# A change to a kernel

A Trainium2 kernel in raw Bass. Each change is traced through the code before it is run; then its result is given, and at the end why.

## The inputs

From the reference program:

~~~python
kernel_name = 'mk_sandwich_d4_jaxref_r4_51ba25'
~~~

The reference program's inputs, by name, type and shape:

~~~text
L0_attn_x: float32 [4, 1024, 256]
L0_attn_w_q: float32 [256, 256]
L0_attn_w_k: float32 [256, 256]
L0_attn_w_v: float32 [256, 256]
L0_attn_w_o: float32 [256, 256]
L0_ffn_W: float32 [256, 256]
L0_ffn_b: float32 [256]
L0_ffn_lora_down: float32 [4, 100]
L0_ffn_lora_up: float32 [50, 4]
L0_ffn_down_aux: float32 [100, 256]
L0_ffn_up_aux: float32 [256, 50]
L1_attn_Wq: float32 [256, 256]
L1_attn_bq: float32 [256]
L1_attn_Wk: float32 [256, 32]
L1_attn_bk: float32 [32]
L1_attn_Wv: float32 [256, 32]
L1_attn_bv: float32 [32]
L1_attn_Wo: float32 [256, 256]
L1_attn_bo: float32 [256]
L1_ffn_gate_w: float32 [256, 16]
L1_ffn_gate_b: float32 [16]
L1_ffn_shared_wg: float32 [256, 128]
L1_ffn_shared_wu: float32 [256, 128]
L1_ffn_shared_wd: float32 [128, 256]
L1_ffn_experts_wg: float32 [16, 256, 128]
L1_ffn_experts_wu: float32 [16, 256, 128]
L1_ffn_experts_wd: float32 [16, 128, 256]
L2_attn_in_proj_w: float32 [1024, 256]
L2_attn_conv_w: float32 [512, 1, 4]
L2_attn_conv_b: float32 [512]
L2_attn_x_proj_w: float32 [96, 512]
L2_attn_dt_proj_w: float32 [512, 64]
L2_attn_dt_proj_b: float32 [512]
L2_attn_A_log: float32 [512, 16]
L2_attn_D: float32 [512]
L2_attn_out_proj_w: float32 [256, 512]
L2_ffn_w1_w: float32 [1024, 256]
L2_ffn_w1_s: float32 [1024]
L2_ffn_w2_w: float32 [1024, 256]
L2_ffn_w2_s: float32 [1024]
L2_ffn_h1_w: float32 [1024, 1024]
L2_ffn_h1_s: float32 [1024]
L2_ffn_h2_w: float32 [1024, 1024]
L2_ffn_h2_s: float32 [1024]
L2_ffn_w3_w: float32 [256, 1024]
L2_ffn_w3_s: float32 [256]
L3_attn_Wq: float32 [256, 256]
L3_attn_Wk: float32 [256, 256]
L3_attn_Wv: float32 [256, 256]
L3_attn_Wo: float32 [256, 256]
L3_attn_rel_emb: float32 [32, 16]
L3_ffn_W1: float32 [1024, 256]
L3_ffn_b1: float32 [1024]
L3_ffn_W2: float32 [256, 1024]
L3_ffn_b2: float32 [256]
~~~

## The kernel

This version passes the check below. Parts that the changes do not touch are left out, as marked.

~~~python
from contextlib import ExitStack
import numpy as np
import concourse.bass as bass
from concourse import mybir
F32 = mybir.dt.float32
BF16 = mybir.dt.bfloat16
I32 = mybir.dt.int32
U32 = mybir.dt.uint32
ALU = mybir.AluOpType
ACT = mybir.ActivationFunctionType
AX = mybir.AxisListType.X
P = 128
BATCH, SEQ, D = 4, 1024, 256
TOKENS = BATCH * SEQ
TILES = TOKENS // P
KC = D // P
BT = 4
TB = BT * P
NB = TILES // BT
SEQ_TILES = SEQ // P
HEADS, HD = 16, 16
SPLIT = 6
STACK = SPLIT * HD
LN_EPS = 1e-5
def wait(eng, sem, value):
    if not isinstance(value, int) or value > 0:
        eng.wait_ge(sem, value)
# ... lines 28 to 45 left out
class Scope:
# ... lines 47 to 49 left out
    def sb(self, name, shape, dt=F32):
        return self.ctx.enter_context(self.nc.sbuf_tensor(f"{self.name}_{name}", shape, dt))
    def sem(self, name):
        self.sems.append(self.nc.alloc_semaphore(f"{self.name}_{name}"))
        return self.sems[-1]
    def release(self):
        for sem in self.sems:
# ... lines 57 to 60 left out
        self.chip, self.nc = chip, chip.nc
# ... lines 62 to 88 left out
class PreNorm:
    def __init__(self, chip, s, source=None, turned=False):
        self.chip, self.nc, self.source, self.spread = chip, chip.nc, source, turned
        self.rows = s.sb("pre_rows", [P, BT, D])
# ... lines 93 to 95 left out
        self.turned = s.sem("turned")
# ... lines 97 to 103 left out
    def apply(self, v, n, rows_used=None):
        wait(v, self.turned, n)
# ... lines 106 to 116 left out
    def tensor(self, pe, n):
# ... lines 118 to 125 left out
        last.then_inc(self.turned, 1)
    def scalar(self, act, n, parity, used, count):
        wait(act, self.turned, n + 1)
        wait(act, used, count)
        self.nc.scalar.copy(self.xt[:, parity], self.chip.psum[:, 0:KC, :]).then_inc(self.xt_ready, 1)
class PostNorm:
    def __init__(self, chip, s, bank, source=None, banks=()):
        self.chip, self.nc = chip, chip.nc
# ... lines 134 to 138 left out
        self.rows = s.sb("post_rows", [P, BT, D])
        self.rows_ready = s.sem("post_rows_ready")
        self.added = s.sem("added")
    def vector(self, v, n, parity=0):
        self.statistics(v, parity)
        self.apply(v, n, parity)
    def statistics(self, v, parity=0):
        self.norm.statistics(v, lambda k: self.outs[parity][:, k, :])
    def apply(self, v, n, parity=0):
# ... lines 148 to 150 left out
    def gpsimd(self, g, n, x=None):
# ... lines 152 to 154 left out
        self.nc.gpsimd.tensor_tensor(x, x, self.rows[:], ALU.add).then_inc(self.added, 1)
# ... lines 156 to 159 left out
        loaded, cleared = s.sem("loaded"), s.sem("cleared")
# ... lines 161 to 184 left out
def projection(chip, name, weight, bias=None, source=None, lora=None, turned=False):
    nc = chip.nc
    with ExitStack() as ctx:
# ... lines 188 to 191 left out
        loaded, weight_ready = s.sem("loaded"), s.sem("weight_ready")
# ... lines 193 to 201 left out
        loads = 1 + (bias is not None) + (4 if lora else 0)
        block = ctx.enter_context(nc.Block())
        @block.sync
        def _(sp):
            sp.dma_start(w[:], weight.rearrange("(c p) n -> p c n", p=P)).then_inc(loaded, 16)
            if bias is not None:
                sp.dma_start(b[:], bias).then_inc(loaded, 16)
# ... lines 209 to 212 left out
        def _(pe):
            pre.tensor(pe, 0)
            pe.wait_ge(loaded, 16 * loads)
# ... lines 216 to 227 left out
            def step(n, parity, last_block=False):
                wait(pe, pre.xt_ready, n + 1)
                wait(pe, post.rows_ready, n - 1)
                for k in range(BT):
                    if k == BT // 2 and not last_block:
                        pre.tensor(pe, n + 1)
                    o = post.outs[parity][:, k, :]
                    for c in range(KC):
                        last = nc.tensor.matmul(o, pre.xt[:, parity, c, k * P:(k + 1) * P], w[:, c, :],
                                                start=(c == 0), stop=(c == KC - 1 and bias is None))
                    if bias is not None:
                        last = nc.tensor.matmul(o, chip.ones[0:1, :], b[:], start=False, stop=True)
                last.then_inc(projected, 1)
            paired(pe, NB, lambda n, par: step(n, par, isinstance(n, int) and n == NB - 1))
        @block.vector
        def _(v):
            pre.vector(v, 0)
            if lora:
# ... lines 246 to 248 left out
                v.wait_ge(loaded, 16 * loads)
                v.wait_ge(small_done, 3)
                nc.vector.tensor_tensor(w[:], w[:], chip.psum[:, 6:8, 0:D], ALU.add).then_inc(weight_ready, 1)
            pre.vector(v, 1)
            def step(n, parity):
                more = not (isinstance(n, int) and n >= NB - 2)
                if more:
                    pre.statistics(v, n + 2)
                wait(v, projected, n + 1)
                post.statistics(v, parity)
                if more:
                    pre.apply(v, n + 2)
                post.apply(v, n, parity)
            paired(v, NB, step)
        @block.gpsimd
        def _(g):
            pre.gpsimd(g, 0)
            pre.gpsimd(g, 1)
            def step(n, parity):
                if not (isinstance(n, int) and n >= NB - 2):
                    pre.gpsimd(g, n + 2)
                mine = None
                if turned:
                    mine = chip.x[:].rearrange("p (t h) d -> p t h d", h=2)[:, bass.ds((n - parity) * 2, BT), parity, :]
                post.gpsimd(g, n, mine)
# ... lines 274 to 278 left out
            def step(n, parity):
                if not (isinstance(n, int) and n >= NB - 2):
                    pre.scalar(act, n + 2, parity, projected, n + 1)
            paired(act, NB, step)
class Parts:
# ... lines 284 to 286 left out
        self.parts = s.sb(name + "_parts", [P, 3, width], BF16)
    def vector(self, v, value, p=P):
        nc, rest, parts = self.nc, self.rest, self.parts
# ... lines 290 to 296 left out
def attention_inputs(chip, name, wq, wk, wv, scratch, v_sb, rope=None, scale=1.0):
    nc = chip.nc
    with ExitStack() as ctx:
# ... lines 300 to 303 left out
        loaded = s.sem("loaded")
        q_done, k_done, v_done = s.sem("q_done"), s.sem("k_done"), s.sem("v_done")
        used = [s.sem("q_used"), s.sem("k_used")]
# ... lines 307 to 317 left out
        def _(sp):
# ... lines 319 to 323 left out
            def step(n, parity):
                for j in range(2):
                    wait(sp, cut[j], n + 1)
                    for part in range(3):
                        rows = scratch[j, part, :, bass.ds(n * TB, TB)]
                        for c in range(KC):
                            to = rows.rearrange("(h c e) t -> c h e t", c=KC, e=HD // KC)[c] if rope else \
                                rows[c * P:(c + 1) * P, :]
                            sp.dma_start(to, qk[j].parts[:, part, c * TB:(c + 1) * TB]).then_inc(stored[j], 16)
# ... lines 333 to 336 left out
        def _(pe):
            pre.tensor(pe, 0)
            pe.wait_ge(loaded, 16 * (5 if rope else 3))
            def step(n, parity):
                wait(pe, pre.xt_ready, n + 1)
                xt = pre.xt[:, parity]
                for j, done in ((0, q_done), (1, k_done)):
                    wait(pe, used[j], n)
# ... lines 345 to 349 left out
                if not (isinstance(n, int) and n == NB - 1):
# ... lines 351 to 359 left out
        def _(act):
            pre.scalar(act, 0, 0, v_done, 0)
            pre.scalar(act, 1, 1, v_done, 0)
            def step(n, parity):
                wait(act, v_done, n + 1)
                nc.scalar.copy(v_sb[:, bass.ds(n * BT, BT), :, 0:HD],
                               v_bank.rearrange("p k (h d) -> p k h d", d=HD)).then_inc(v_used, 1)
                if not (isinstance(n, int) and n >= NB - 2):
                    pre.scalar(act, n + 2, parity, v_done, n + 1)
            paired(act, NB, step)
        @block.gpsimd
        def _(g):
            nc.gpsimd.memset(v_sb[:, :, :, HD:HD + 1], 1.0)
            pre.gpsimd(g, 0)
            def step(n, parity):
                if not (isinstance(n, int) and n == NB - 1):
                    pre.gpsimd(g, n + 1)
            paired(g, NB, step)
        @block.vector
        def _(v):
            pre.vector(v, 0)
            if rope:
                v.wait_ge(loaded, 80)
            def step(n, parity):
                if not (isinstance(n, int) and n == NB - 1):
                    pre.vector(v, n + 1)
                for j, done in ((0, q_done), (1, k_done)):
                    wait(v, done, n + 1)
                    if rope:
                        cs, sn = (t[:, parity * TB:(parity + 1) * TB] for t in (cos, sin))
                        re, im = banks[j][:, 0, :], banks[j][:, 1, :]
                        for o, (x1, y1, x2, y2, op) in enumerate(((re, cs, im, sn, ALU.subtract),
                                                                  (re, sn, im, cs, ALU.add))):
                            nc.vector.tensor_tensor(a[:], x1, y1, ALU.mult)
                            last = nc.vector.tensor_tensor(b[:], x2, y2, ALU.mult)
                            if o:
                                last.then_inc(used[j], 1)
                            v.drain()
                            nc.vector.tensor_tensor(turned_qk[:, o, :], a[:], b[:], op)
                            v.drain()
                    else:
                        nc.vector.tensor_scalar(turned_qk[:], banks[j], scale if j == 0 else 1.0, None,
                                                ALU.mult).then_inc(used[j], 1)
                        v.drain()
                    wait(v, stored[j], n * 96)
                    qk[j].vector(v, turned_qk[:].rearrange("p c t -> p (c t)")).then_inc(cut[j], 1)
            paired(v, NB, step)
def attention_core(chip, name, scratch, v_sb, y, scale, bias=None):
    nc = chip.nc
    items = HEADS * BATCH
    QT = SEQ_TILES
# ... lines 411 to 421 stand in the diff
        k_st = [s.sb(f"k_st{i}", [P, SEQ], BF16) for i in range(SLOTS)]
# ... lines 423 to 430 stand in the diff
        ones_ready = s.sem("ones_ready")
        s1_ready, s1_used = s.sem("s1_ready"), s.sem("s1_used")
# ... lines 433 to 451 stand in the diff
        S2_BANK = [slot % 3 for slot in range(15)] + [1]
        S2_LAST = [4, 2, 4] + [3] * 12 + [2]
        block = ctx.enter_context(nc.Block())
        def near(t):
            first = SEQ - (t + 1) * P - REACH
            lo = max(0, first)
            return lo, min(SEQ, first + NEAR), lo - first
        def pieces(t, half):
            lo, hi = half * 512, (half + 1) * 512
            if not bias:
                return [(1, lo, hi)]
            n0, n1, _ = near(t)
            cuts = [(0, lo, min(hi, n0)), (2, max(lo, n1), hi), (1, max(lo, n0), min(hi, n1))]
            return [c for c in cuts if c[1] < c[2]]
        def source(j, parts, head, batch):
            first, stride, count = parts
            part = D * TOKENS
            base = (j * 3 + first) * part + batch * SEQ
            return bass.AP(tensor=scratch.tensor, offset=base + head * HD * TOKENS,
                           ap=[[stride * part, count], [TOKENS, HD], [1, SEQ]])
        def columns(row, lo, hi):
            if not bias:
                return row[:, lo:hi]
            end = SEQ - 1 - hi
            return row[:, SEQ - 1 - lo:end if end >= 0 else None:-1]
        def moving(stack, rows, half):
# ... lines 478 to 507 stand in the diff
                head = head_of(it, b)
                if not isinstance(it, int) or it >= SLOTS:
                    wait(sp, s2_ready, (it - SLOTS + 1) * 2 * QT)
                for j, stack, groups in ((0, q_st[b], ((0, 1, 3), (0, 1, 2), (0, 1, 1))),
                                         (1, k_st[b], ((0, 0, 3), (1, 0, 2), (2, 0, 1)))):
                    row = 0
                    for g in groups:
# ... lines 515 to 562 stand in the diff
                if slot == 0:
                    wait(pe, row_ready, 64 * (item + 1))
# ... lines 565 to 582 stand in the diff
                if kt == 0:
                    wait(pe, v_ready, item + 1)
                    wait(pe, out_turned, item)
                    wait(pe, s2_used, (item + 1) * 2 * QT)
                for q in range(4):
                    last = nc.tensor.matmul(outT[q * 32:(q + 1) * 32, :], vs[b % 2][:, kt, :],
                                            probs[b % 2][:, kt, q * QUARTER:(q + 1) * QUARTER],
                                            start=(kt == 0), stop=(kt == QT - 1))
                if kt == QT - 1:
                    pe.drain()
                    pe.sem_inc(pv_done, 1)
            def step(it, m, passes):
                late = None
                for slot in range(16):
                    if late:
                        pass1(*late)
                    if "2" in passes:
                        pass2(it, m, slot // 2, slot % 2)
# ... lines 601 to 607 stand in the diff
            steps(pe, step)
        @block.vector
        def _(v):
            for i in range(SLOTS):
                last = nc.vector.memset(k_st[i][STACK:STACK + 2, :], 1.0)
# ... lines 613 to 721 stand in the diff
            def exponential(item, b, t, half):
                slot = 2 * t + half
                scores = s2[S2_BANK[slot]]
                if slot == 0:
                    wait(act, pv_done, item - 1)
                wait(act, s2_ready, item * 2 * QT + slot + 1)
                for kind, c0, c1 in pieces(t, half):
                    add = {} if kind == 1 else {"bias": far_now[b % 2][:, 2 - kind:3 - kind]}
                    last = nc.scalar.activation(columns(probs[b % 2][:, t, :], c0, c1),
                                                scores[:, c0 - half * 512:c1 - half * 512],
                                                ACT.Exp, scale=scale, **add)
                last.then_inc(s2_used, 1)
            def step(it, m, passes):
                for slot in range(16):
                    if "2" in passes:
                        exponential(it, m, slot // 2, slot % 2)
            steps(act, step)
def bias_tables(chip, name, rel_emb, onehot, tables, far):
    nc = chip.nc
    buckets = rel_emb.shape[0]
    with ExitStack() as ctx:
        s = Scope(nc, ctx, name)
        emb, hot = s.sb("emb", [buckets, HEADS]), s.sb("hot", [buckets, 4 * SEQ])
        ends = s.sb("ends", [buckets, 2, P])
        vals = s.sb("vals", [HEADS, 4 * SEQ])
        loaded, made, copied, stored = s.sem("loaded"), s.sem("made"), s.sem("copied"), s.sem("stored")
        spread, far_made = s.sem("spread"), s.sem("far_made")
        block = ctx.enter_context(nc.Block())
        @block.sync
        def _(sp):
            sp.dma_start(emb[:], rel_emb).then_inc(loaded, 16)
            sp.dma_start(hot[:], onehot).then_inc(loaded, 16)
            sp.wait_ge(copied, 1)
            sp.dma_start(tables.rearrange("j h i -> h j i"), vals[:].rearrange("h (j i) -> h j i", j=2))\
                .then_inc(stored, 16)
            sp.wait_ge(stored, 16)
# ... lines 758 to 770 left out
        def _(v):
            v.wait_ge(loaded, 32)
            for i, at in enumerate((2 * SEQ - 2, 0)):
                last = nc.vector.tensor_copy(ends[:, i, :], hot[:, at:at + 1].to_broadcast([buckets, P]))
            last.then_inc(spread, 1)
            nc.vector.memset(far[:, :, 1:2], 0.0)
# ... lines 777 to 779 left out
            for i in range(2):
                nc.vector.tensor_copy(far[:, :, 2 * i], chip.psum[:, i, 0:HEADS])
def ternary_mlp(chip, name, w1, b1, w2, b2):
# ... lines 783 to 786 left out
    with ExitStack() as ctx:
# ... lines 788 to 794 left out
        loaded, summed, totals, ternary = s.sem("loaded"), s.sem("summed"), s.sem("totals"), s.sem("ternary")
# ... lines 796 to 830 left out
        def _(v):
            pre.vector(v, 0)
            v.wait_ge(loaded, 64)
            for i, w in enumerate((wa, wb)):
                last = nc.vector.tensor_reduce(out=sums[:, i:i + 1], in_=w[:].rearrange("p a b -> p (a b)"),
                                               axis=AX, op=ALU.add, apply_absolute_value=True)
# ... lines 837 to 854 left out
            def step(n, parity):
                if not (isinstance(n, int) and n == NB - 1):
                    pre.vector(v, n + 1)
                wait(v, projected, n + 1)
                post.vector(v, n)
# ... lines 860 to 863 left out
            def step(n, parity):
                if not (isinstance(n, int) and n == NB - 1):
                    pre.gpsimd(g, n + 1)
                post.gpsimd(g, n)
            paired(g, NB, step)
        @block.scalar
        def _(act):
            pre.scalar(act, 0, 0, projected, 0)
            act.wait_ge(loaded, 64)
            def step(n, parity):
                wait(act, projected, n)
                for j in range(HT):
                    wait(act, hid_ready, n * HT + j + 1)
                    nc.scalar.activation(h[:, j, :], chip.psum[:, 4 + j % 4, :], ACT.Gelu,
                                         bias=bias1[:, j:j + 1]).then_inc(hid_used, 1)
                if not (isinstance(n, int) and n == NB - 1):
                    pre.scalar(act, n + 1, 1 - parity, hid_ready, (n + 1) * HT)
            paired(act, NB, step)
def mixture(chip, name, gate_w, gate_b, w_up, wd, iota_row):
# ... lines 883 to 886 left out
    with ExitStack() as ctx:
# ... lines 888 to 903 left out
        loaded, loaded_w = s.sem("loaded"), s.sem("loaded_w")
# ... lines 905 to 957 left out
            def step(n, parity):
                wait(act, scored, n + 1)
                nc.scalar.activation(sigmoid[:], logits, ACT.Sigmoid).then_inc(score_ready, 1)
                for e in range(E):
                    p = (e + parity) % 2
                    wait(act, pair_ready, n * E + e + 1)
                    wait(act, h_ready, n * E + e - 1)
                    nc.scalar.activation(gate[:, p, :], chip.psum[:, 4 + 2 * p, :], ACT.Silu).then_inc(gate_ready, 1)
                    if e == 6 and not (isinstance(n, int) and n == NB - 1):
                        pre.scalar(act, n + 1, 1 - parity, out_ready, n * E)
            paired(act, NB, step)
        @block.vector
        def _(v):
# ... lines 971 to 997 left out
            def step(n, parity):
# ... lines 999 to 1005 left out
                def gather(e):
                    wait(v, out_ready, n * E + e + 1)
                    if e == 0:
                        nc.vector.tensor_tensor(acc[:], out, pre.rows[:], ALU.add).then_inc(out_used, 1)
# ... lines 1010 to 1029 left out
            def step(n, parity):
                if not (isinstance(n, int) and n == NB - 1):
                    pre.gpsimd(g, n + 1)
                post.gpsimd(g, n)
            paired(g, NB, step)
def windowed_inputs(chip, name, w_in, b_in, k_bias, v_bias, scratch, k_scratch, v_scratch, window):
    nc = chip.nc
    KV = k_scratch.shape[1]
    half, padded, v_rows = window // 2, SEQ + window, v_scratch.shape[1]
    with ExitStack() as ctx:
# ... lines 1040 to 1046 left out
        loaded, zeroed = s.sem("loaded"), s.sem("zeroed")
        q_done, kv_done, q_used, k_used = s.sem("q_done"), s.sem("kv_done"), s.sem("q_used"), s.sem("k_used")
        v_ready, q_cut, k_cut = s.sem("v_ready"), s.sem("q_cut"), s.sem("k_cut")
# ... lines 1050 to 1056 left out
        def _(sp):
# ... lines 1058 to 1063 left out
            for b in range(BATCH):
                for at in (0, half + SEQ):
                    for part in range(3):
                        sp.dma_start(k_scratch[part, :, b, at:at + half], zb[0:KV, 0:half]).then_inc(ends_stored, 16)
# ... lines 1068 to 1072 left out
            def step(n, parity):
                wait(sp, q_cut, n + 1)
                for part in range(3):
                    for c in range(KC):
                        sp.dma_start(scratch[0, part, c * P:(c + 1) * P, bass.ds(n * TB, TB)],
                                     q_parts.parts[:, part, c * TB:(c + 1) * TB]).then_inc(q_stored, 16)
                wait(sp, k_cut, n + 1)
                b = n // 2 if isinstance(n, int) else (n - parity) // 2
                at = half + parity * TB
                for part in range(3):
                    sp.dma_start(k_scratch[part, :, b, at:at + TB] if isinstance(b, int) else
                                 k_scratch[part, :, bass.ds(b, 1), at:at + TB],
                                 k_parts.parts[0:KV, part, :]).then_inc(k_stored, 16)
                wait(sp, v_ready, n + 1)
# ... lines 1087 to 1099 left out
            def step(n, parity):
                if not (isinstance(n, int) and n == NB - 1):
                    pre.gpsimd(g, n + 1)
            paired(g, NB, step)
        @block.tensor
        def _(pe):
            pre.tensor(pe, 0)
            pe.wait_ge(loaded, 64)
            def step(n, parity):
# ... lines 1109 to 1119 left out
                wait(pe, v_ready, n)
# ... lines 1121 to 1130 left out
        def _(act):
            pre.scalar(act, 0, 0, kv_done, 0)
            pre.scalar(act, 1, 1, kv_done, 0)
            def step(n, parity):
                wait(act, kv_done, n + 1)
                if not (isinstance(n, int) and n < 2):
                    pairs = n // 2 if isinstance(n, int) else (n - parity) // 2
                    wait(act, v_stored[parity], 16 * pairs)
                nc.scalar.copy(v_f[:, parity], v_bank).then_inc(v_ready, 1)
                if not (isinstance(n, int) and n >= NB - 2):
                    pre.scalar(act, n + 2, parity, kv_done, n + 1)
            paired(act, NB, step)
        @block.vector
        def _(v):
            pre.vector(v, 0)
            v.wait_ge(loaded, 64)
            def step(n, parity):
                if not (isinstance(n, int) and n == NB - 1):
                    pre.vector(v, n + 1)
                v.drain()
                wait(v, q_done, n + 1)
                for c in range(KC):
                    last = nc.vector.tensor_scalar(q_f[:, c, :], q_bank[:, c, :], bq[:, c:c + 1], None, ALU.add)
                last.then_inc(q_used, 1)
                v.drain()
                wait(v, q_stored, n * 96)
                q_parts.vector(v, q_f[:].rearrange("p c t -> p (c t)")).then_inc(q_cut, 1)
                wait(v, kv_done, n + 1)
                nc.vector.tensor_scalar(k_f[:], k_bank, bk[:], None, ALU.add).then_inc(k_used, 1)
                v.drain()
                wait(v, k_stored, n * 48)
                k_parts.vector(v, k_f[:], KV).then_inc(k_cut, 1)
            paired(v, NB, step)
def windowed_core(chip, name, scratch, k_scratch, v_scratch, y, window, band_mask):
    nc = chip.nc
    KV = k_scratch.shape[1]
    GROUPS = KV // HD
# ... lines 1168 to 1171 left out
    with ExitStack() as ctx:
        s = Scope(nc, ctx, name)
        q_st = [s.sb(f"q_st{i}", [P, SEQ], BF16) for i in range(BATCH)]
        k_st = s.sb("k_st", [P, GROUPS, BATCH, padded], BF16)
        v_sb = s.sb("v", [P, BATCH, CH, KV])
        mask = s.sb("mask", [P, KEYS], BF16)
        probs = [s.sb(f"probs{i}", [P, BT, KEYS]) for i in range(2)]
        near, rest = [s.sb(f"near{i}", [P, BT, P]) for i in range(2)], [s.sb(f"rest{i}", [P, BT, P]) for i in range(2)]
        negmax, sums, inv = s.sb("negmax", [P, 2, BT]), s.sb("sums", [P, 4, BT]), s.sb("inv", [P, BT])
        loaded = s.sem("loaded")
        stacked = [s.sem(f"stacked{i}") for i in range(BATCH)]
        scored, max_ready, exp_ready = s.sem("scored"), s.sem("max_ready"), s.sem("exp_ready")
        turned, near_ready, rest_ready = s.sem("turned"), s.sem("near_ready"), s.sem("rest_ready")
        pv_done, pv_used = s.sem("pv_done"), s.sem("pv_used")
# ... lines 1186 to 1193 left out
        def place(n, m):
            head = n // 8 if isinstance(n, int) else (n - m) // 8
# ... lines 1196 to 1205 left out
        def _(sp):
            sp.dma_start(mask[:], band_mask).then_inc(loaded, 16)
            sp.dma_start(v_sb[:], v_scratch.rearrange("b (c p) d -> p b c d", p=P)).then_inc(loaded, 16)
            part = KV * BATCH * padded
            for g in range(GROUPS):
                row = 0
                for first, count in ((0, 3), (1, 2), (2, 1)):
                    sp.dma_start(k_st[row:row + count * HD, g].rearrange("p b t -> p (b t)"),
                                 bass.AP(tensor=k_scratch.tensor,
                                         offset=k_scratch.offset + first * part + g * HD * BATCH * padded,
# ... lines 1216 to 1218 left out
            def load(head, b, first=False):
                if not first:
                    wait(sp, scored, 8 * (head - 1) + 2 * b + 2)
                row = 0
                for count in (3, 2, 1):
                    src = bass.AP(tensor=scratch.tensor, offset=head * HD * TOKENS + b * SEQ,
                                  ap=[[D * TOKENS, count], [TOKENS, HD], [1, SEQ]])
                    sp.dma_start(q_st[b][row:row + count * HD, :], src).then_inc(stacked[b], 16)
                    row += count * HD
# ... lines 1228 to 1233 left out
        def _(pe):
            pe.wait_ge(loaded, 16 * (2 + 3 * GROUPS))
            def step(n, m):
                known = isinstance(n, int)
                if not known or n + 1 < UNITS:
                    head, b, half, par = place(n + 1, (m + 1) % 8)
                    if half == 0:
                        wait(pe, stacked[b], 48 * (head + 1))
# ... lines 1242 to 1255 left out
                if not known or 1 <= n <= UNITS:
# ... lines 1257 to 1267 left out
                    pe.sem_inc(pv_done, 1)
                if not known or 0 <= n < UNITS:
# ... lines 1270 to 1276 left out
                    last.then_inc(turned, 1)
            steps(pe, step)
        @block.vector
        def _(v):
            def step(n, m):
                known = isinstance(n, int)
                if not known or n + 1 < UNITS:
                    par = (m + 1) % 2
                    wait(v, scored, n + 2)
                    nc.vector.tensor_reduce(out=negmax[:, par, :], in_=score[par][:, :, 0:KEYS], axis=AX,
                                            op=ALU.max, negate=True).then_inc(max_ready, 1)
                if not known or n >= 2:
                    head, b, half, par = place(n - 2, (m + 6) % 8)
# ... lines 1290 to 1295 left out
                    mine = slice(g * HD, (g + 1) * HD) if isinstance(g, int) else bass.ds(g * HD, HD)
# ... lines 1297 to 1300 left out
                if not known or 1 <= n <= UNITS:
                    wait(v, pv_done, n)
# ... lines 1303 to 1311 left out
        def _(act):
            def step(n, m):
                known = isinstance(n, int)
                if not known or n + 1 < UNITS:
# ... lines 1316 to 1319 left out
                    for k in range(BT):
                        last = nc.scalar.activation(probs[par][:, k, :], score[par][:, k, 0:KEYS], ACT.Exp,
                                                    bias=negmax[:, par, k:k + 1],
                                                    accum_out=sums[:, (m + 1) % 4, k:k + 1])
# ... lines 1324 to 1330 left out
class ScaledNorm(Norm):
# ... lines 1332 to 1343 left out
    def scalar(self, act, n, rows, out):
        act.wait_ge(self.rstd_ready, n + 1)
        for k in range(BT):
            last = self.nc.scalar.activation(out(k), rows(k), ACT.Identity, scale=self.rstd[:, k:k + 1],
                                             bias=self.shift[:, k:k + 1])
        return last
def scan_and_mlp(chip, name, a, m):
# ... lines 1351 to 1360 left out
    LOADS = UNITS // 2
    WR, BR, DR, CR, LB = 4, 4, 4, 4, 4
    DA, H = 4, 6
    with ExitStack() as ctx:
# ... lines 1365 to 1378 left out
        rows, xt, xtl = s.sb("rows", [P, BT, D]), s.sb("xt", [P, KC, TB]), s.sb("xtl", [P, KC, TB])
# ... lines 1380 to 1388 left out
        loaded, decay_ready, decay_exp = s.sem("loaded"), s.sem("decay_ready"), s.sem("decay_exp")
# ... lines 1390 to 1508 left out
        def _(g):
            nc.gpsimd.memset(xc[:, :, 0:TAPS - 1], 0.0)
            pre.gpsimd(g, 0)
            def unit_product(n, k):
                st, mt, m2 = unit(k)
                load = n * LOADS + k // 2
# ... lines 1515 to 1555 left out
        def _(pe):
            def turn(src, c, group):
                bank = bank_for(pe, group)
                for k in range(BT):
                    last = nc.tensor.transpose(banks[:, bank, k * P:(k + 1) * P],
                                               src[:, k, c * P:(c + 1) * P], chip.ident[:])
                last.then_inc(filled[bank], 1)
# ... lines 1563 to 1599 left out
            def mlp_out(b, i):
                bank = bank_for(pe, f"out{b}.{i}")
                wo = [weight_for(pe, b, HT // 2 + 2 * HT + j) for j in range(2)]
                for k in range(2):
                    t = 2 * i + k
                    for j in range(HT):
                        moved(pe, f"hid{b}.{HT + j}")
                        at = (j % 4) * D
# ... lines 1608 to 1610 left out
            def pair(b, j):
                w = weight_for(pe, b, j // 2)
                for i, kind in enumerate(("gate", "up")):
                    bank = bank_for(pe, f"{kind}{b}.{j}")
                    for c in range(KC):
                        moved(pe, f"turn_l{b}.{c}")
                        at = ((j % 2 * 2 + i) * KC + c) * P
# ... lines 1618 to 1903 left out
def build(nc, a, out):
    with ExitStack() as ctx:
        chip = Chip(nc, ctx)
        load_tokens(chip, a["x"])
        scratch = nc.dram_tensor("qk_parts", (2, 3, D, TOKENS), BF16).ap()
# ... lines 1909 to 1920 left out
        if "L1_attn" in PHASES:
            window = 64
            padded = SEQ + window
            k_scratch = nc.dram_tensor("k_parts", (3, 2 * HD, BATCH, padded), BF16).ap()
# ... lines 1925 to 1987 left out
    last = w3.reshape(2, HT // 2, P, D).transpose(0, 2, 1, 3).reshape(2, P, -1)
# ... lines 1989 to 2000 left out
    far = 8 + (np.log(np.maximum(n, 1).astype(np.float32) / np.float32(8)) / np.float32(np.log(16.0))
               * np.float32(8)).astype(np.int32)
# ... lines 2003 to 2014 left out
~~~

## The check

Each version is built for the chip and then run in the instruction-level simulator with its race detector on. The run must end, and the outputs must be finite and agree with the reference within bounds. A version can fail by a data race, a semaphore race, a deadlock, NaN or inf, wrong values, a read of memory that it has not written, or a refusal by the build. The simulator fills memory that was never written with NaN and refuses most reads of bytes that still belong to an earlier tile.

## Change 1, to the kernel above

~~~diff
--- before.py
+++ after.py
@@ -411,11 +411,13 @@
     SLOTS = BATCH
     REACH = 92
     NEAR = P + 2 * REACH
+    WIDTH = SEQ + (QT - 1) * P
     LOW = -3e38
     QUARTER = SEQ // 4
     KINDS = 3
     BLOCK = 32
     NEXT = 4
+    PERIOD = 2 * BATCH if bias else BATCH
     with ExitStack() as ctx:
         s = Scope(nc, ctx, name)
         q_st = [s.sb(f"q_st{i}", [P, SEQ], BF16) for i in range(SLOTS)]
@@ -423,8 +425,10 @@
         probs = [s.sb(f"probs{i}", [P, QT, SEQ]) for i in range(2)]
         vs = [s.sb(f"vs{i}", [P, QT, BLOCK]) for i in range(2)]
         turned = [s.sb(f"turned{i}", [P, QT, BLOCK]) for i in range(2)]
+        peak = s.sb("peak", [P, 2, QT])
         rsum = [s.sb(f"rsum{i}", [P, QT, 1]) for i in range(2)]
-        negmax = s.sb("negmax", [P, QT])
+        minus = s.sb("minus", [P, QT, 1])
+        zero = s.sb("zero", [P, QT])
         nm = s.sb("nm", [P, BLOCK], BF16)
         nm_rows = [s.sb(f"nm_rows{i}", [P, BLOCK], BF16) for i in range(2)]
         stacked = [s.sem(f"stacked{i}") for i in range(SLOTS)]
@@ -433,19 +437,20 @@
         s2_ready, s2_used = s.sem("s2_ready"), s.sem("s2_used")
         row_turned, row_ready = s.sem("row_turned"), s.sem("row_ready")
         v_ready = s.sem("v_ready")
-        pv_done, out_turned, sum_ready, normed = s.sem("pv_done"), s.sem("out_turned"), s.sem("sum_ready"), s.sem("normed")
+        pv_done, out_turned, normed = s.sem("pv_done"), s.sem("out_turned"), s.sem("normed")
+        nm_high, nm_ready, v_zeroed = s.sem("nm_high"), s.sem("nm_ready"), s.sem("v_zeroed")
+        inverted, negated, s1_seen = s.sem("inverted"), s.sem("negated"), s.sem("s1_seen")
         if bias:
-            band = s.sb("band", [P, 2, 2, NEAR])
-            band_now = s.sb("band_now", [P, NEAR])
+            table = s.sb("table", [P, 2, WIDTH])
+            band = s.sb("band", [P, 2, NEAR])
             far = bias[2]
             far_now = [s.sb(f"far_now{i}", [P, KINDS]) for i in range(2)]
-            parts = s.sb("parts", [P, QT, KINDS])
-            band_ready = s.sem("band_ready")
+            negmax = s.sb("negmax", [P, QT])
+            band_ready = [s.sem(f"band_ready{i}") for i in range(2)]
             band_used = s.sem("band_used")
             band_parts = s.sb("band_parts", [P, 2, 3, NEAR], BF16)
             band_rest = s.sb("band_rest", [P, NEAR])
-            cut_now = s.sb("cut_now", [P, 3, NEAR], BF16)
-            band_cut = s.sem("band_cut")
+            band_cut, cut_step = s.sem("band_cut"), s.sem("cut_step")
         s1 = [chip.psum[:, 2 * i:2 * i + 2, :].rearrange("p b t -> p (b t)") for i in range(2)]
         s2 = [chip.psum[:, i, :] for i in (4, 5, 7)]
         outT = chip.psum[:, 6, 0:QUARTER]
@@ -478,30 +483,31 @@
             return columns(stack[0:rows, :], half * 512, (half + 1) * 512)
         PV_SLOTS = (2, 6, 10, 14)
         def steps(eng, step):
-            step(-2, 2, "b")
-            step(-1, 3, "ab")
+            step(-2, PERIOD - 2, "b")
+            step(-1, PERIOD - 1, "ab")
             step(0, 0, "ab2ln")
             step(1, 1, "ab23l")
             for m in range(2, 5):
-                step(m, m % 4, "ab23ln")
-            with eng.Fori(1, items // 4 - 3) as i:
-                for m in range(1, 5):
-                    step(4 * i + m, m % 4, "ab23ln")
+                step(m, m % PERIOD, "ab23ln")
+            with eng.Fori(0, (items - 16) // PERIOD) as i:
+                for m in range(5, 5 + PERIOD):
+                    step(PERIOD * i + m, m % PERIOD, "ab23ln")
             for m in range(items - 11, items - 3):
-                step(m, m % 4, "ab23l")
-            step(items - 3, 1, "ab23")
-            step(items - 2, 2, "a23")
-            step(items - 1, 3, "23")
+                step(m, m % PERIOD, "ab23ln" if m == items - 9 else "ab23l")
+            step(items - 3, (items - 3) % PERIOD, "ab23")
+            step(items - 2, (items - 2) % PERIOD, "a23")
+            step(items - 1, (items - 1) % PERIOD, "23")
             step(items, 0, "3")
         def head_of(it, b):
-            return it // BATCH if isinstance(it, int) else (it - b) // BATCH
-        def parity_of(head):
-            return head % 2 if isinstance(head, int) else bass.ds(head % 2, 1)
+            return it // BATCH if isinstance(it, int) else (it - b % BATCH) // BATCH
+        def loads(it, b):
+            head = head_of(it, b)
+            return 32 * (head // 2 + 1 if isinstance(head, int) else (head - b // BATCH) // 2 + 1)
         def tile(it, m, slot, passes):
             if slot % 2 or ("b" if slot >= NEXT else "a") not in passes:
                 return None
             ahead = 2 if slot >= NEXT else 1
-            return it + ahead, (m + ahead) % 4, (slot - NEXT) // 2 % QT
+            return it + ahead, (m + ahead) % PERIOD, (slot - NEXT) // 2 % QT
         @block.sync
         def _(sp):
             def load(it, b):
@@ -515,48 +521,49 @@
                         sp.dma_start(stack[row:row + g[2] * HD, :], source(j, g, head, b))\
                             .then_inc(stacked[b], 16)
                         row += g[2] * HD
-            def load_band(head):
-                parity, at = head % 2, head * 2 * SEQ
+            def load_bias(head, parity):
+                at = head * 2 * SEQ
                 if not isinstance(head, int):
-                    parity, at, loaded = bass.ds(sp.snap(parity), 1), sp.snap(at), sp.snap(32 * head)
-                    sp.wait_ge(band_ready, loaded)
-                    sp.wait_ge(band_used, loaded)
-                elif head:
-                    sp.wait_ge(band_ready, 32 * head)
-                    wait(sp, band_used, 32 * (head if head >= 2 else 0))
-                for j in range(2):
-                    rows = bias[1 - j]
-                    sp.dma_start(band[:, parity, j, :],
-                                 bass.AP(tensor=rows.tensor, offset=rows.offset + SEQ - P - REACH + at,
-                                         ap=[[1, P], [1, NEAR]])).then_inc(band_ready, 16)
+                    at, used = sp.snap(at), sp.snap(32 * head - 32)
+                    sp.wait_ge(s1_used, used)
+                    sp.wait_ge(band_used, used)
+                elif head >= 2:
+                    sp.wait_ge(s1_used, 32 * (head - 1))
+                    sp.wait_ge(band_used, 32 * (head - 1))
+                sp.dma_start(table[:, parity, :],
+                             bass.AP(tensor=bias[1].tensor, offset=bias[1].offset + at,
+                                     ap=[[1, P], [1, WIDTH]])).then_inc(band_ready[parity], 16)
+                sp.dma_start(band[:, parity, :],
+                             bass.AP(tensor=bias[0].tensor, offset=bias[0].offset + SEQ - P - REACH + at,
+                                     ap=[[1, P], [1, NEAR]])).then_inc(band_ready[parity], 16)
             if bias:
-                load_band(0)
+                load_bias(0, 0)
             for b in range(3):
                 load(b, b)
             if bias:
-                load_band(1)
+                load_bias(1, 1)
             def step(it, m, passes):
                 if "l" in passes:
-                    load(it + 3, (m + 3) % 4)
+                    load(it + 3, (m + 3) % BATCH)
                 if "a" in passes:
                     wait(sp, row_turned, it + 2)
-                    rows = q_st[(m + 1) % 4][STACK:STACK + 2, :].rearrange("a (t q r) -> a t q r", q=4, r=BLOCK)
+                    rows = q_st[(m + 1) % BATCH][STACK:STACK + 2, :].rearrange("a (t q r) -> a t q r", q=4, r=BLOCK)
                     for q in range(4):
                         sp.dma_start(rows[:, :, q, :], nm_rows[(m + 1) % 2][q * BLOCK:q * BLOCK + 2 * QT, :])\
                             .then_inc(row_ready, 16)
-                if bias and m == 0 and "n" in passes:
-                    load_band(head_of(it, 0) + 2)
+                if bias and m % BATCH == 3 and "n" in passes:
+                    load_bias(head_of(it, m) + 2, m // BATCH)
             steps(sp, step)
         @block.tensor
         def _(pe):
             def pass1(item, b, t):
                 if t == 0:
-                    wait(pe, stacked[b], 96 * (head_of(item, b) + 1))
+                    wait(pe, stacked[b % BATCH], 96 * (head_of(item, b) + 1))
                 wait(pe, s1_used, item * QT + t - 1)
                 for half in range(2):
                     last = nc.tensor.matmul(s1[t % 2][:, half * 512:(half + 1) * 512],
-                                            q_st[b][0:STACK, t * P:(t + 1) * P],
-                                            moving(k_st[b], STACK, half), start=True, stop=True)
+                                            q_st[b % BATCH][0:STACK, t * P:(t + 1) * P],
+                                            moving(k_st[b % BATCH], STACK, half), start=True, stop=True)
                 last.then_inc(s1_ready, 1)
             def pass2(item, b, t, half):
                 slot = 2 * t + half
@@ -565,18 +572,18 @@
                     wait(pe, ones_ready, 1)
                 near_ones = [c for c in pieces(t, half) if bias and c[0] == 1]
                 head = head_of(item, b)
-                if near_ones and b == 0:
+                if near_ones and b % BATCH == 0:
                     wait(pe, band_cut, head + 1)
                 wait(pe, s2_used, item * 2 * QT + slot - S2_LAST[slot] + 1)
                 scores = s2[S2_BANK[slot]]
-                last = nc.tensor.matmul(scores, k_st[b][0:STACK + 2, t * P:(t + 1) * P],
-                                        moving(q_st[b], STACK + 2, half), start=True, stop=not near_ones)
+                last = nc.tensor.matmul(scores, k_st[b % BATCH][0:STACK + 2, t * P:(t + 1) * P],
+                                        moving(q_st[b % BATCH], STACK + 2, half), start=True, stop=not near_ones)
                 for _, c0, c1 in near_ones:
                     lo, _, at = near(t)
                     at += c0 - lo
                     for part in range(3):
                         last = nc.tensor.matmul(scores[:, c0 - half * 512:c1 - half * 512], chip.identb[:],
-                                                band_parts[:, parity_of(head), part, at:at + c1 - c0],
+                                                band_parts[:, b // BATCH, part, at:at + c1 - c0],
                                                 start=False, stop=(part == 2))
                 last.then_inc(s2_ready, 1)
             def pass3(item, b, kt):
@@ -601,7 +608,7 @@
                     job, late = tile(it, m, slot, passes), None
                     if slot in PV_SLOTS and "3" in passes:
                         for kt in range(2):
-                            pass3(it - 1, (m + 3) % 4, 2 * PV_SLOTS.index(slot) + kt)
+                            pass3(it - 1, (m - 1) % PERIOD, 2 * PV_SLOTS.index(slot) + kt)
                         late = job
                     elif job:
                         pass1(*job)
@@ -613,109 +620,102 @@
             last.then_inc(ones_ready, 1)
             nc.vector.memset(nm[:], 0.0)
             v.drain()
-            if bias:
-                nc.vector.memset(parts[:], LOW)
-                v.drain()
-                v.sem_inc(band_used, 32)
-            def band_at(item, b, j, lo, width):
-                head = head_of(item, b)
-                return band[:, head % 2 if isinstance(head, int) else bass.ds(head % 2, 1), j, lo:lo + width]
+            v.sem_inc(v_zeroed, 1)
             def maximum(item, b, t):
                 if t == 0:
-                    v.drain()
-                    if bias and b == 0:
-                        wait(v, band_ready, 32 * (head_of(item, b) + 1))
-                        mine = band_at(item, b, 0, 0, NEAR)
-                        nc.vector.tensor_copy(band_now[:], mine)
-                        v.drain()
+                    wait(v, nm_ready, item - 1)
+                    if bias and b % BATCH == 0:
+                        wait(v, band_ready[b // BATCH], loads(item, b))
                 wait(v, s1_ready, item * QT + t + 1)
                 if not bias:
-                    nc.vector.tensor_reduce(out=negmax[:, t:t + 1], in_=s1[t % 2], axis=AX, op=ALU.max,
+                    nc.vector.tensor_reduce(out=peak[:, b % 2, t:t + 1], in_=s1[t % 2], axis=AX, op=ALU.max,
                                             negate=True).then_inc(s1_used, 1)
                     return
-                lo, hi, at = near(t)
-                for kind, c0, c1 in ((0, 0, lo), (2, hi, SEQ)):
-                    if c0 < c1:
-                        nc.vector.tensor_reduce(out=parts[:, t, kind:kind + 1], in_=s1[t % 2][:, c0:c1], axis=AX,
-                                                op=ALU.max)
-                nc.vector.tensor_tensor_reduce(out=s1[t % 2][:, lo:hi], in0=s1[t % 2][:, lo:hi],
-                                               in1=band_now[:, at:at + hi - lo], scale=1.0, scalar=LOW,
-                                               op0=ALU.add, op1=ALU.max, accum_out=parts[:, t, 1:2])\
+                rows = table[:, b // BATCH, t * P:t * P + SEQ]
+                v.sem_inc(s1_seen, 1)
+                nc.vector.tensor_tensor_reduce(out=s1[t % 2], in0=s1[t % 2], in1=rows, scale=1.0, scalar=LOW,
+                                               op0=ALU.add, op1=ALU.max, accum_out=peak[:, b % 2, t:t + 1])\
                     .then_inc(s1_used, 1)
-            def cut_band(item, b):
-                head = head_of(item, b)
-                mine = band_at(item, b, 1, 0, NEAR)
-                v.drain()
-                nc.vector.tensor_copy(cut_now[:, 0], mine)
-                v.drain()
-                nc.vector.tensor_tensor(band_rest[:], mine, cut_now[:, 0], ALU.subtract)
-                v.drain()
-                v.sem_inc(band_used, 32)
-                nc.vector.tensor_copy(cut_now[:, 1], band_rest[:])
-                v.drain()
-                nc.vector.tensor_tensor(cut_now[:, 2], band_rest[:], cut_now[:, 1], ALU.subtract)
-                v.drain()
-                wait(v, s2_ready, (item - BATCH) * 2 * QT)
-                nc.vector.tensor_copy(band_parts[:, parity_of(head)], cut_now[:]).then_inc(band_cut, 1)
-            def cut_maximum(item, b):
-                v.drain()
-                if bias:
-                    head = head_of(item, b)
-                    mine = far[:, head:head + 1, :] if isinstance(head, int) else far[:, bass.ds(head, 1), :]
-                    nc.vector.tensor_tensor(parts[:], parts[:], mine.to_broadcast([P, QT, KINDS]),
-                                            ALU.add)
-                    v.drain()
-                    nc.vector.tensor_reduce(out=negmax[:], in_=parts[:], axis=AX, op=ALU.max, negate=True)
-                    v.drain()
-                    nc.vector.memset(parts[:, 0:1, 2:3], LOW)
-                    nc.vector.memset(parts[:, QT - 1:QT, 0:1], LOW)
-                    wait(v, s2_used, (item - 1) * 2 * QT)
-                nc.vector.tensor_copy(nm[:, 0:QT], negmax[:])
-                if bias:
-                    nc.vector.tensor_copy(far_now[b % 2][:].unsqueeze(1), mine)
-                v.drain()
-                nc.vector.tensor_tensor(nm[:, QT:2 * QT], negmax[:], nm[:, 0:QT], ALU.subtract)
-                v.drain()
+            def turn_maximum(item, b):
+                wait(v, nm_ready, item + 1)
                 wait(v, row_ready, 64 * (item - 1))
                 nc.vector.transpose(nm_rows[b % 2][:], nm[:]).then_inc(row_turned, 1)
             def turn(item, b):
                 wait(v, pv_done, item + 1)
                 wait(v, normed, item - 1)
                 nc.vector.transpose(turned[b % 2][:].rearrange("p g d -> p (g d)"), outT).then_inc(out_turned, 1)
-                v.drain()
-                nc.vector.reciprocal(rsum[b % 2][:], turned[b % 2][:, :, HD:HD + 1]).then_inc(sum_ready, 1)
             def step(it, m, passes):
                 for slot in range(16):
-                    if bias and m == 3 and slot == 9 and "a" in passes:
-                        cut_band(it + 1, 0)
-                    if slot == NEXT and "a" in passes:
-                        cut_maximum(it + 1, (m + 1) % 4)
+                    if slot == 2 * NEXT and "a" in passes:
+                        turn_maximum(it + 1, (m + 1) % PERIOD)
                     job = tile(it, m, slot, passes)
                     if job:
                         maximum(*job)
                     if slot == 15 and "3" in passes:
-                        turn(it - 1, (m + 3) % 4)
+                        turn(it - 1, (m - 1) % PERIOD)
             steps(v, step)
         @block.gpsimd
         def _(g):
             for t in vs:
                 nc.gpsimd.memset(t[:], 0.0)
+            nc.gpsimd.memset(minus[:], -1.0)
+            nc.gpsimd.memset(zero[:], 0.0)
             g.drain()
+            g.wait_ge(v_zeroed, 1)
             def copy_v(item, b):
                 h = head_of(item, b)
                 wait(g, pv_done, item - 1)
-                nc.gpsimd.tensor_copy(vs[b % 2][:, :, 0:HD + 1], v_sb[:, b * QT:(b + 1) * QT, h, :]).then_inc(v_ready, 1)
+                nc.gpsimd.tensor_copy(vs[b % 2][:, :, 0:HD + 1], v_sb[:, b % BATCH * QT:(b % BATCH + 1) * QT, h, :]).then_inc(v_ready, 1)
             def normalise(item, b):
                 head = head_of(item, b)
-                wait(g, sum_ready, item + 1)
-                rows = y[:, b * QT:(b + 1) * QT, bass.ds(head * HD, HD)]
+                wait(g, out_turned, item + 1)
+                wait(g, normed, item - 1)
+                rows = y[:, b % BATCH * QT:(b % BATCH + 1) * QT, bass.ds(head * HD, HD)]
+                nc.gpsimd.tensor_tensor(rsum[b % 2][:], turned[b % 2][:, :, HD:HD + 1], minus[:], ALU.pow).then_inc(inverted, 1)
+                wait(g, inverted, item + 1)
                 nc.gpsimd.tensor_tensor(rows, turned[b % 2][:, :, 0:HD], rsum[b % 2][:].to_broadcast([P, QT, HD]),
                                         ALU.mult).then_inc(normed, 1)
+            def cut_maximum(item, b):
+                wait(g, s1_used, (item + 1) * QT)
+                wait(g, row_turned, item)
+                mine = peak[:, b % 2, :]
+                if bias:
+                    head = head_of(item, b)
+                    wait(g, s2_used, (item - 1) * 2 * QT)
+                    nc.gpsimd.tensor_tensor(negmax[:], mine, minus[:, :, 0], ALU.mult).then_inc(negated, 1)
+                    nc.gpsimd.tensor_copy(far_now[b % 2][:].unsqueeze(1),
+                                          far[:, head:head + 1, :] if isinstance(head, int) else far[:, bass.ds(head, 1), :])
+                    mine = negmax[:]
+                    wait(g, negated, item + 1)
+                nc.gpsimd.tensor_tensor(nm[:, 0:QT], mine, zero[:], ALU.add).then_inc(nm_high, 1)
+                wait(g, nm_high, item + 1)
+                nc.gpsimd.tensor_tensor(nm[:, QT:2 * QT], mine, nm[:, 0:QT], ALU.subtract).then_inc(nm_ready, 1)
+            def cut_band(item, b):
+                head = head_of(item, b)
+                wait(g, band_ready[b // BATCH], loads(item, b))
+                wait(g, s2_ready, (item - BATCH) * 2 * QT)
+                mine = band[:, b // BATCH, :]
+                high, middle, low = (band_parts[:, b // BATCH, i] for i in range(3))
+                none = zero[:, 0:1].to_broadcast([P, NEAR])
+                nc.gpsimd.tensor_tensor(high, mine, none, ALU.add).then_inc(cut_step, 1)
+                wait(g, cut_step, 3 * head + 1)
+                nc.gpsimd.tensor_tensor(band_rest[:], mine, high, ALU.subtract).then_inc(cut_step, 1)
+                wait(g, cut_step, 3 * head + 2)
+                g.sem_inc(band_used, 32)
+                nc.gpsimd.tensor_tensor(middle, band_rest[:], none, ALU.add).then_inc(cut_step, 1)
+                wait(g, cut_step, 3 * head + 3)
+                nc.gpsimd.tensor_tensor(low, band_rest[:], middle, ALU.subtract).then_inc(band_cut, 1)
             def step(it, m, passes):
                 if "2" in passes:
                     copy_v(it, m)
-                if "3" in passes:
-                    normalise(it - 1, (m + 3) % 4)
+                if "3" in passes and not (isinstance(it, int) and it < 2):
+                    normalise(it - 2, (m - 2) % PERIOD)
+                if isinstance(it, int) and it == items:
+                    normalise(it - 1, (m - 1) % PERIOD)
+                if "a" in passes:
+                    cut_maximum(it + 1, (m + 1) % PERIOD)
+                if bias and m % BATCH == 3 and "a" in passes:
+                    cut_band(it + 1, (m + 1) % PERIOD)
             steps(g, step)
         @block.scalar
         def _(act):
~~~

### Trace

1. Hunks in order.
- Constants: `WIDTH` = 1024+7*128 = 1920. `PERIOD` is 8 with bias, else 4.
- Buffers: `peak`, `minus`, `zero`, `table` are added, `band` is halved, `negmax` moves under bias, and `parts`, `band_now`, `cut_now` go.
- Semaphores: `nm_high`, `nm_ready`, `v_zeroed`, `inverted`, `negated`, `s1_seen`, `cut_step` and two `band_ready` are added. `sum_ready` goes.
- `steps`, `head_of`, `loads`, `tile`: new period.
- sync: `load_bias` per head parity.
- tensor: `b % BATCH` and `b // BATCH`.
- vector: one full-width `tensor_tensor_reduce` per tile. The splits and the reciprocal leave.
- gpsimd: reciprocal by `pow`, `cut_maximum`, `cut_band`.

2. Loop coverage. With bias, `Fori(0, 6)` and m 5..12 give items 5 to 8*5+12 = 52. Without bias, `Fori(0, 12)` and m 5..8 end at 44+8 = 52. The tail runs 53..60, then 61, 62, 63, 64. For item 12 in trip 0, m % 8 = 4 and `head_of` gives (12-0)/4 = 3, with parity 4//4 = 1. Items and residues agree everywhere, -2 with 6 included.

3. Band loads. `load_bias` fires at m%4 == 3 with "n": step 3 gives head 2 parity 0, step 7 gives head 3 parity 1, and step 55 gives head 15. Step 59 lacks "n", so head 16 is never asked for. Each head adds 2*16 = 32 to its parity's semaphore. Head 2 needs `loads` = 32*(1+1) = 64 on semaphore 0, and head 3 the same on semaphore 1. In register form, (head - b//4)//2 + 1 matches.
Can head 2 overwrite head 0's table early? `wait_ge(s1_used, 32*(head - 1))` is 32, i.e. items 0..3 times 8 tiles, all completed. `band_used` 32 comes from `cut_band` of head 0, after `cut_step` 2, when both reads of `band` are complete. Vector and gpsimd had already seen 32 on that semaphore, so two loads of one parity cannot mix their counts.

4. Table addressing. Element [p, i] is T[p+i], and tile t reads T[p+128t+c]. The old band gave SEQ-P-REACH+p+lo-first = p+128t+lo, the same index. The largest is 127+1919 = 2046, inside 2048. Far columns formerly added `far` kinds 0 and 2. Whether `bias[1]` holds those constants rests on the onehot lines left out. A softmax offset that differs slightly cancels against the sums column, so this is not a visible fault.

5. `peak`. It is written at `peak[:, b % 2, t]`. The non-bias path negates in the reduce; the bias path multiplies by `minus` into `negmax`. Signs agree. Reuse: `maximum(item)` at t = 0 waits `nm_ready` item-1, so the cut of item-2, the last reader of that half, is complete. The reader waits `s1_used` (item+1)*8, covering t = 7.

6. `nm`. Columns 16..31 are zeroed by vector, drained, then `v_zeroed`, and gpsimd waits for 1. The high part is waited on through `nm_high` before the low part reads it. The transpose waits `nm_ready` item+1. The next cut waits `row_turned` item, which closes write-after-read. `nm_rows[b % 2]` still waits `row_ready` 64*(item-1), as before.

7. `far_now`. It is overwritten after `s2_used` (item-1)*16, which is the end of item-2's exponentials, its last reader. Its copy carries no increment. Is it complete before scalar reads it? Two gpsimd instructions follow it, ending in `nm_ready`. The Trainium skill's GPSIMD page says each core starts N+1 only after its share of N, and an instruction completes when all eight cores have. So `nm_ready` implies the copy, then `row_turned`, `row_ready`, `s2_ready` lead to the activation.
That page also warns that one Pool instruction may read stale bytes another core wrote. Here every operand stays on its own partition, and each dependent pair has a wait as well.

8. Deadlock, middle trip it = 8. Vector slots 0 and 2 do item 9 tiles 6 and 7. Slot 4 does item 10 tile 0 and needs `nm_ready` 9, which is the cut of item 8 in gpsimd step 7. Slot 8 needs `nm_ready` 10, the cut of item 9 in gpsimd step 8. That sits behind `copy_v(8)` (`pv_done` 7), `normalise(6)` (`out_turned` 7, vector step 7), `s1_used` 80 (vector slot 2), `row_turned` 9 (vector step 7) and `s2_used` 128 (item 7, which tensor computes in step 7). None depends on vector slot 8.
First trip: step -1 slot 8 needs the cut of item 0, which needs `s1_used` 8 from slot 2, with the other waits skipped. Last: step 62 cuts item 63; step 63 has no "a".

9. `cut_band`. It runs at steps -1, 3, ..., 59, giving 16 heads. `cut_step` values 3h+1, 3h+2, 3h+3 match three increments per head. `band_parts` of head h is overwritten after `s2_ready` (item-4)*16, when head h-2's passes are finished. Tensor waits `band_cut` head+1, posted by the last write. `band_rest` is written and read only on gpsimd, partition by partition.

10. `normalise`. Items 0..61 run at steps 2..63, then 62 and 63 at step 64. `turn(item)` waits `normed` item-1, so item-2 has been read. `rsum` is protected by `normed` item-1 and its read by `inverted` item+1. `v_sb` and `y` slices use `b % BATCH * QT`, i.e. 0..31. The final `turn(63)` needs `normed` 62, reached in gpsimd step 63.

11. Removed vector drains. Among the waits that went are those for values vector no longer consumes itself, such as `negmax` and `band_now`. `s1_seen` is incremented but never waited on, which is harmless.

12. Operand legality. No gpsimd operand lies in PSUM. Vector has one PSUM input and an SBUF table, with an fp32 output. `pow` in a gpsimd `tensor_tensor` is new in the printed lines. The Trainium skill does not say whether it is allowed. Bases are positive sums, so the value is finite.

13. Space per partition, assuming `x`, `y` and `v_sb` are fp32: `x` 32768, `y` 32768, `v_sb` 34816, `q_st`+`k_st` 16384, `probs` 65536, `vs`+`turned` 4096, `band_parts` 3744, `band_rest` 1248, `table` 15360, `band` 2496. The sum is 209216. Small tensors (`peak` 64, `rsum` 64, `minus` and `zero` 64, `nm` and rows 192, `far_now` 24, `negmax` 32) make 209656. Identities, ones and `far` add about 1500, giving about 211100 against about 212,800. It fits by under 2 KiB, but the `Chip` buffers and the dtypes are in lines left out, so this stays a risk.

14. Weighing. No ordering, count or index fault was found. The riskiest new access is the table overwrite at step 3, closed by `sp.wait_ge(s1_used, 32 * (head - 1))`. What remains is a build refusal, for space or for `pow`. The forecast is a pass.

Verdict before the run: it passes the check (chance of passing: 77 in 100).

### Result

The version was refused by the build.

~~~text
negative_wait: it waits on a semaphore against a negative constant, or a register that may be negative, for which a chip waits for ever: leave such a wait out: ['DVE_tmp_34155', 'Pool_tmp_35034']
loaded_wait: it waits on a semaphore against a value that is loaded from memory and that nothing bounds; a chip waits for ever on a negative one: load it with value_load(min_val=, max_val=), which asserts them, or wait against max(value, 0): ['DVE_tmp_34155', 'Pool_tmp_35034']
~~~

## Trying a fix

Both messages name the same two registers, `DVE_tmp_34155` and `Pool_tmp_35034`: wait counts whose lower bound the build cannot establish. The register-form counts with a new shape shared by vector and gpsimd are the `band_ready` waits in `maximum` and `cut_band`, both from `loads`. Inside the loop these serve items 8i+8 with b = 0 and 8i+12 with b = 4. For the latter, `(head - b // BATCH) // 2` subtracts 1 from an already divided value and divides again. The real count, 32*(i+2), is never negative; most likely the bound is lost through that subtraction and second division. Step 3 checked only the value. The repair must give the same count in a form that stays bounded. One division of `it - b` by `PERIOD`, shaped like `head_of`, does so for both waits. Other printed loop counts are linear or divide once, and are not named.

~~~diff
--- before.py
+++ after.py
@@ -502,6 +502,6 @@
             return it // BATCH if isinstance(it, int) else (it - b % BATCH) // BATCH
         def loads(it, b):
-            head = head_of(it, b)
-            return 32 * (head // 2 + 1 if isinstance(head, int) else (head - b // BATCH) // 2 + 1)
+            pair = it // PERIOD if isinstance(it, int) else (it - b) // PERIOD
+            return 32 * (pair + 1)
         def tile(it, m, slot, passes):
             if slot % 2 or ("b" if slot >= NEXT else "a") not in passes:
~~~

For items 8i+8 and 8i+12 the patched count is (8i+8)//8+1 = i+2, times 32, equal to the old value; constant items agree too. The subtraction is now inside the single division, the shape that `head_of` uses in accepted waits. No count, order or buffer changes. The remaining risk is a fault hidden by the refusal, such as the `far_now` copy without an increment, or a bound lost elsewhere. A pass is more likely than not. Chance of passing: 77 in 100.

The patched version passed the check.

The run confirms that the rewritten `loads` gives a form the build accepts and that the refusal hid no second fault that this check finds; the patched version was not run on a chip. The patch keeps every wait and the value of every count. The old counts were never negative either, so it removes no wait that would have hung: it only writes the same number in a form that the build accepts. That the second division loses the bound stays an inference, since subtraction and division were changed together. No other printed place needs mending.

## Why change 1 failed

The rule comes from the message: a wait count held in a register must be one that the build can show is not negative, and a correct value alone does not satisfy it.

Before the change, vector's `band_ready` wait in `maximum` used `32 * (head_of(item, b) + 1)`: one division, with only a constant added afterwards. No printed wait count subtracted from a divided value and divided the result again. The change to one semaphore per head parity brought that form in. The patched line subtracts before its only division and gives the same number.

On a chip. The build refuses this version, so no program exists and nothing reaches a chip.

The trace in hindsight. Step 3 stopped short, though its values are right. It evaluated `loads` for heads 2 and 3, found 64 both times, and closed with "In register form, (head - b//4)//2 + 1 matches". It took a correct value to be enough, and never asked whether the builder can show that a register wait value is not negative.

The printed code gave reason to ask. The helper `wait` tests `not isinstance(value, int) or value > 0`, so it drops non-positive constants but passes every register value through. The sync value `32 * head - 32` also subtracts after a division, but there `head` is `head_of(it, m) + 2`, and the build accepted it unchanged.

Step 14 drew the false conclusion: it left only space and `pow` as reasons for a build refusal, and forecast a pass. The patch touches neither, and the patched version passed. The item ranges of step 2 and the `band_ready` totals of step 3 recount correctly.

To carry over. When a change computes a wait value from a loop register, check that the builder can see it is not negative as well as that its values are right. A subtraction after a floor division deserves a check of its own, and a single subtraction and division by the loop's period was accepted here.
